# A change to a kernel

A Trainium2 kernel in raw Bass. Each change is traced through the code before it is run; then its result is given, and at the end why.

## The inputs

From the reference program:

~~~python
kernel_name = 'mk_adaln_d1_jaxref_r8_b07b06'
~~~

The reference program's inputs, by name, type and shape:

~~~text
L0_attn_x: float32 [4, 1024, 128]
L0_attn_A_log: float32 [128, 16]
L0_attn_B_param: float32 [128, 16]
L0_attn_C_param: float32 [128, 16]
L0_attn_log_dt: float32 [128]
L0_attn_in_w: float32 [256, 128]
L0_attn_in_b: float32 [256]
L0_attn_out_w: float32 [128, 128]
L0_attn_out_b: float32 [128]
L0_attn_ln_g: float32 [128]
L0_attn_ln_b: float32 [128]
L0_ffn_W_proj: float32 [128, 128]
L0_ffn_b_proj: float32 [128]
L0_ffn_W_gate: float32 [128, 8]
L0_ffn_W1: float32 [8, 128, 512]
L0_ffn_b1: float32 [8, 512]
L0_ffn_ln1_g: float32 [8, 512]
L0_ffn_ln1_b: float32 [8, 512]
L0_ffn_W2: float32 [8, 512, 128]
L0_ffn_b2: float32 [8, 128]
L0_ffn_ln_g: float32 [128]
L0_ffn_ln_b: float32 [128]
L0_c: float32 [4, 128]
L0_wmod: float32 [128, 768]
~~~

## The kernel

This version passes the check below. Parts that the changes do not touch are left out, as marked.

~~~python
import concourse.bass as bass
from concourse import mybir
from contextlib import ExitStack
FP32 = mybir.dt.float32
BF16 = mybir.dt.bfloat16
I32 = mybir.dt.int32
ALU = mybir.AluOpType
ACT = mybir.ActivationFunctionType
AX = mybir.AxisListType
P = 128
B, L, D = 4, 1024, 128
NS = 16
IC = L // P
NT = B * IC
HT = IC // 2
N = B * L
E, H = 8, 512
KC = H // P
CAPACITY = int(2.0 * N / E)
MAX_TILES = N // P + E - 1
QD = 32
JQ = P // QD
LN_EPS = 1e-5
LOG_LO = -18.420680743952367
PJ = D + E
RING = 3
AHEAD = 5
TRING = 6
class Steps:
    def __init__(self, eng, sem):
        self.eng, self.sem, self.base, self.n = eng, sem, 0, 0
    def mark(self, ins):
        ins.then_inc(self.sem, 1)
        self.n += 1
        return self.now()
    def now(self):
        return self.base + self.n
    def settle(self, upto=None):
        self.eng.wait_ge(self.sem, self.now() if upto is None else upto)
    def enter(self, i, per):
        self.start, self.per = self.base + self.n, per
        self.base, self.n = self.start + i * per, 0
    def leave(self, rounds):
        assert self.n == self.per, (self.n, self.per)
        self.base, self.n = self.start + rounds * self.per, 0
def adaln_program(nc, x, A_log, B_param, C_param, log_dt, in_w, in_b, out_w, out_b, ln_g, ln_b,
                  W_proj, b_proj, W_gate, W1, b1, ln1_g, ln1_b, W2, b2, f_ln_g, f_ln_b, c, wmod, out):
    k_pad = nc.dram_tensor("k_pad", [D, 2 * P], FP32, kind="Internal").ap()
    la_rows = nc.dram_tensor("la_rows", [D, NS], FP32, kind="Internal").ap()
    xf_rows = nc.dram_tensor("xf_rows", [N, D], FP32, kind="Internal").ap()
    y_rows = nc.dram_tensor("y_rows", [N, D], FP32, kind="Internal").ap()
    ctx = ExitStack()
    with ctx:
        def sb(name, shape, dt=FP32):
            return ctx.enter_context(nc.sbuf_tensor(name, shape, dt))
        def sem(name):
            return ctx.enter_context(nc.semaphore(name))
        X = sb("X", [P, B, IC, D])
        Hh = sb("Hh", [P, B, IC, D])
        U = sb("U", [P, IC, B, D])
        Z = sb("Z", [P, IC, B, D])
        BIG = sb("BIG", [P, TRING * 4 * JQ * P])
        T = BIG[:, :].rearrange("p (s g j r) -> p s g j r", s=TRING, g=4, j=JQ)
        W1s = BIG[:, 0:E * H].rearrange("p (e h) -> p e h", e=E)
        W2s = BIG[:, E * H:2 * E * H].rearrange("p (e k d) -> p e k d", e=E, k=KC)
        SBk = sb("SBk", [P, QD, JQ, IC * B])
        V = sb("V", [P, QD, P])
        Wst = sb("Wst", [P, (D + 1) * NS])
        XF = U[:, :, :, :].rearrange("p a b d -> p (a b) d")
        KN = SBk[:, 0:NS].rearrange("p g j m -> p g (j m)")
        NR = sb("NR", [P, IC, D])
        NTt = sb("NTt", [P, IC, P])
        YT2 = V[:, 0:IC, :]
        YS = sb("YS", [P, 2, 4, P])
        St = sb("St", [P, IC, QD, B])
        Stmp = sb("Stmp", [P, QD, B])
        MOD = sb("MOD", [P, B, 4, D])
        GT = YS[:, 0]
        GT2 = YS[:, 1]
        GL = sb("GL", [P, B, D])
        GLB = sb("GLB", [P, B, D])
# ... lines 82 to 86 left out
        AL = sb("AL", [P, NS])
        BP = sb("BP", [P, NS])
        CP = sb("CP", [P, NS])
        LD = sb("LD", [P, 1])
        EA = sb("EA", [P, NS])
        DT = sb("DT", [P, 1])
        LA32 = sb("LA32", [P, QD])
        CB32 = sb("CB32", [P, QD])
        LAT = sb("LAT", [P, QD])
        CBT = sb("CBT", [P, QD])
        AQ = sb("AQ", [P, QD])
        KP = sb("KP", [P, 2 * P])
# ... lines 99 to 117 left out
        WPG = sb("WPG", [P, PJ])
        WPB = sb("WPB", [P, B, PJ])
        row_in = sb("row_in", [3, 2 * D])
        row_out = sb("row_out", [3, D])
        row_pj = sb("row_pj", [3, PJ])
        row_pb = sb("row_pb", [3, B * PJ])
        part_in = sb("part_in", [3, 2 * D], BF16)
        part_out = sb("part_out", [3, D], BF16)
        part_pb = sb("part_pb", [3, B * PJ], BF16)
# ... lines 127 to 135 left out
        BR = BIG[0:3, 2 * E * H:2 * E * H + (E * H + E * D) // 2].bitcast(BF16)
# ... lines 137 to 146 left out
        LG = flat_w[:, 0:NT * E].rearrange("p (t e) -> p t e", e=E)
# ... lines 148 to 172 left out
        OR = flat_s[:, 0:NT * P // 2].bitcast(BF16).rearrange("p (t r) -> p t r", t=NT)
        OT = flat_s[:, NT * P // 2:NT * P // 2 + NT * 3 * MAX_TILES // 2].bitcast(BF16).rearrange(
# ... lines 175 to 185 left out
        NH = flat_v[:, 0:RING * H].rearrange("p (u h) -> p u h", u=RING)
        AT = flat_v[:, RING * H:2 * RING * H].rearrange("p (u k q) -> p u k q", u=RING, k=KC)
        XG = flat_v[:, 2 * RING * H:2 * RING * H + RING * D].rearrange("p (u d) -> p u d", u=RING)
        XT = flat_v[:, 2 * RING * H + RING * D:2 * RING * (H + D)].rearrange("p (u d) -> p u d", u=RING)
        FO = flat_w[:, NT * E:NT * E + RING * D].rearrange("p (u d) -> p u d", u=RING)
# ... lines 191 to 194 left out
        PS = ctx.enter_context(nc.psum_tensor("PS", [P, 8, 512], FP32))
# ... lines 196 to 218 left out
        s_aq = sem("chunk_decay_ready")
# ... lines 220 to 224 left out
        s_me = sem("modulation_copied")
# ... lines 226 to 228 left out
        s_wge = sem("router_weight_copied")
        s_r2 = sem("projection_bias_products")
        s_r2e = sem("projection_weights_ready")
        s_gl = sem("final_gates_ready")
        s_b3 = sem("bias_parts_ready")
# ... lines 234 to 237 left out
        s_vh = sem("modulated_variances_ready")
        s_rh = sem("modulated_rstds_ready")
        s_nb = sem("norm_shifts_ready")
        s_var1 = sem("hidden_variance_ready")
        s_rsd1 = sem("hidden_rstd_ready")
        s_n = sem("norm_rows_ready")
        s_tp = sem("rows_transposed")
        s_nt = sem("transposes_copied")
        s_uz = sem("in_products")
        s_uze = sem("in_products_used")
        s_sin = sem("chunk_inputs")
        s_st = sem("chunk_states_ready")
        s_sbd = sem("block_states_ready")
        s_in = sem("conv_inside_done")
        s_y = sem("conv_bank_done")
        s_ys = sem("conv_bank_copied")
        s_yt = sem("conv_bank_transposed")
        s_yz = sem("gated_bank_ready")
        s_tp2 = sem("gated_rows_transposed")
        s_nt2 = sem("gated_transposes_copied")
        s_op = sem("out_products")
        s_tp3 = sem("norm2_rows_transposed")
        s_nt3 = sem("norm2_transposes_copied")
        s_pj = sem("projections")
        s_pje = sem("projections_copied")
        s_xf = sem("projected_rows_in_dram")
        s_w12 = sem("expert_weights_loaded")
        s_yzr = sem("expert_rows_zeroed")
        s_m = sem("assignment_ready")
        s_cnt = sem("counts_ready")
# ... lines 268 to 273 left out
        s_g = [sem(f"rows_gathered{u}") for u in range(RING)]
        s_xp = sem("gathered_transposed")
        s_xt = sem("gathered_transpose_copied")
        s_h = sem("hidden_ready")
        s_nh = sem("hidden_normed")
        s_hp = sem("hidden_transposed")
        s_a = sem("gelu_ready")
        s_o = sem("expert_out")
        s_f = sem("expert_rows_ready")
        s_sc = [sem(f"rows_scattered{u}") for u in range(RING)]
        s_x1 = sem("x1_ready")
        s_x1b = sem("x1_shifted")
        s_yl = [sem(f"expert_rows_loaded{b}") for b in range(B)]
        s_res = sem("result_ready")
        s_out = sem("result_stored")
        s_dve = sem("dve_steps")
        s_pool = sem("pool_steps")
        def pb_product(b):
            return PS[0:3, 0, 0:PJ] if b == B - 1 else PS[0:3, 1, 64 + b * PJ:64 + b * PJ + PJ]
        def bc(ap, shape):
            return ap.to_broadcast(shape)
        block = ctx.enter_context(nc.Block())
        @block.sync
        def _(sp):
            with nc.allow_non_contiguous_dma("small vectors"):
                for dst, src in ((AL[:], A_log), (LD[:], log_dt.rearrange("(d a) -> d a", a=1)),
                                 (BP[:], B_param), (CP[:], C_param)):
                    sp.dma_start(dst, src).then_inc(s_ssm, 16)
                for b in range(B):
                    sp.dma_start(X[:, b], x[b].rearrange("(i p) d -> p i d", p=P)).then_inc(s_x if b else s_x0, 16)
                for dst, src in ((outw, out_w), (wpr[:], W_proj), (wgt[:], W_gate),
                                 (bpc[:], b_proj.rearrange("(d a) -> d a", a=1)),
                                 (lngc[:], ln_g.rearrange("(d a) -> d a", a=1)),
                                 (lnbc[:], ln_b.rearrange("(d a) -> d a", a=1)),
                                 (row_in[:], bass.AP(tensor=in_b.tensor, offset=0, ap=[[0, 3], [1, 2 * D]])),
                                 (row_out[:], bass.AP(tensor=out_b.tensor, offset=0, ap=[[0, 3], [1, D]])),
                                 (row_pj[:, 0:D], bass.AP(tensor=b_proj.tensor, offset=0, ap=[[0, 3], [1, D]]))):
                    sp.dma_start(dst, src).then_inc(s_w, 16)
            sp.wait_ge(s_la, 1)
            sp.dma_start(la_rows, LA32[:, 0:NS]).then_inc(s_ld, 16)
            sp.wait_ge(s_ld, 16)
            sp.dma_start(Wst[:, 0:D * NS],
                         bass.AP(tensor=la_rows.tensor, offset=0, ap=[[0, P], [1, D * NS]])).then_inc(s_lb, 16)
            sp.wait_ge(s_kp, 1)
            sp.dma_start(k_pad, KP[:]).then_inc(s_kd, 16)
            for dst, src in ((gb1[:, 0, :], ln1_g.rearrange("e (k p) -> (e k) p", p=P)),
                             (gb1[:, 1, :], ln1_b.rearrange("e (k p) -> (e k) p", p=P)),
                             (b1n[:], b1.rearrange("e (k p) -> (e k) p", p=P)), (b2n[:], b2)):
                sp.dma_start(dst, src).then_inc(s_e, 16)
            for m, src in enumerate((f_ln_g, f_ln_b)):
                sp.dma_start(lngb[:, m, :], bass.AP(tensor=src.tensor, offset=0, ap=[[0, P], [1, D]])
                             ).then_inc(s_bc, 16)
            def toeplitz(k):
                for j in range(JQ):
                    src = bass.AP(tensor=k_pad.tensor, offset=(QD * j + 4 * k) * 2 * P,
                                  ap=[[1, P], [2 * P, 4], [1, P]])
                    sp.dma_start(T[:, k % TRING, :, j, :], src).then_inc(s_t[k], 16)
            sp.wait_ge(s_kd, 16)
            for k in range(TRING):
                toeplitz(k)
            sp.wait_ge(s_sbz, 2 * B)
            sp.dma_start(y_rows.rearrange("(p t) d -> p (t d)", p=P),
                         SBk[:].rearrange("p g j m -> p (g j m)")).then_inc(s_yzr, 16)
            for k in range(TRING, 8):
                sp.wait_ge(s_in, k - TRING + 1)
                toeplitz(k)
            sp.wait_ge(s_y, 8)
            sp.dma_start(W1s, W1.rearrange("e d h -> d e h")).then_inc(s_w12, 16)
            sp.dma_start(W2s, W2.rearrange("e (k q) d -> q e k d", q=P)).then_inc(s_w12, 16)
            sp.wait_ge(s_b3, 2)
            for q in range(3):
                sp.dma_start(BR1[q:q + 1].rearrange("p e h -> p (e h)"), b1p[:, q, :]).then_inc(s_br, 16)
                sp.dma_start(BR2[q:q + 1].rearrange("p e d -> p (e d)"), b2p[:, q, :]).then_inc(s_br, 16)
            for b in range(B):
                sp.wait_ge(s_pje, 2 * b + 2)
                sp.dma_start(xf_rows[b * L:(b + 1) * L].rearrange("(i p) d -> p i d", p=P),
                             XF[:, b * IC:(b + 1) * IC, :]).then_inc(s_xf, 16)
            for u in range(RING):
                sp.wait_ge(s_sc[u], 16 * (MAX_TILES // RING))
            for b in range(B):
                sp.dma_start(U[:, b * 2:(b + 1) * 2].rearrange("p a b d -> p (a b) d"),
                             y_rows[b * L:(b + 1) * L].rearrange("(i p) d -> p i d", p=P)).then_inc(s_yl[b], 16)
            for b in range(B):
                sp.wait_ge(s_res, b + 1)
                sp.dma_start(out[b].rearrange("(i p) d -> p i d", p=P), Hh[:, b]).then_inc(s_out, 16)
            sp.wait_ge(s_out, 16 * B)
        @block.gpsimd
        def _(pool):
            g = nc.gpsimd
            step = Steps(pool, s_pool)
            def count_up(dst, n, base, per, channel):
                return g.iota(dst, pattern=[[per, n]], base=base, channel_multiplier=channel,
                              allow_small_or_imprecise_dtypes=True)
            step.mark(g.memset(ident[:], 0.0))
            step.mark(g.memset(onesb[:], 1.0))
            count_up(iota_d[:], P, P - 1, -1, 0)
            count_up(iota_d1[:], P, P, -1, 0)
            count_up(part[:], 1, 0, 0, 1)
# ... lines 372 to 377 left out
            g.memset(ones3[:], 1.0).then_inc(s_one, 1)
            pool.wait_ge(s_iota, 1)
            pool.wait_ge(s_one, 1)
            pool.wait_ge(s_la, 2)
            def v_exponents(c):
                n = QD // 4
                g.tensor_tensor(V[:, c * n:c * n + n, :], bc(iota_d1[:].unsqueeze(1), [P, n, P]),
                                bc(LAT[:, c * n:c * n + n].unsqueeze(2), [P, n, P]), ALU.mult).then_inc(s_vl, 1)
            def rstd(w, h, ready, done, count):
                pool.wait_ge(ready, count)
                g.tensor_tensor(rs[:, w, h, :], ve[:, w, h, :], half[:, 0:HT], ALU.pow).then_inc(done, 1)
            def zero_states(q):
                n = QD // (2 * B)
                g.memset(SBk[:, n * q:n * q + n].rearrange("p g j m -> p (g j m)"), 0.0).then_inc(s_sbz, 1)
            v_exponents(0)
            v_exponents(1)
# ... lines 394 to 396 left out
            v_exponents(3)
            pool.wait_ge(s_kp, 1)
            zero_states(0)
            def norm_step(q, h, clear):
                if clear:
                    pool.wait_ge(s_n, q - 2)
                rstd(1, 1 - h, s_vh, s_rh, q)
                rstd(0, 1 - h, s_vx, s_rx, q + 2)
                zero_states(q)
            for q in range(1, 2 * B - 1):
                norm_step(q, q % 2, q > 2)
            pool.wait_ge(s_n, 5)
            rstd(1, 0, s_vh, s_rh, 2 * B - 1)
            zero_states(2 * B - 1)
            pool.wait_ge(s_n, 6)
            rstd(1, 1, s_vh, s_rh, 2 * B)
            count_up(iota_b[:], P, 0, 1, 0)
# ... lines 414 to 422 left out
            g.affine_select(out=lower[:], in_=onesb[:], pattern=[[1, P]], compare_op=ALU.is_gt, fill=0.0,
                            base=0, channel_multiplier=-1).then_inc(s_one, 1)
            pool.wait_ge(s_gl, 1)
            for q in range(2 * B):
                pool.wait_ge(s_n, 2 * B + q - 1)
                rstd(1, q % 2, s_vh, s_rh, 2 * B + q + 1)
                b, t = q // 2, HT * (q % 2)
                g.tensor_tensor(Hh[:, b, t:t + HT], X[:, b, t:t + HT], bc(GLB[:, b:b + 1, :], [P, HT, D]),
                                ALU.add).then_inc(s_x1b, 1)
            pool.wait_ge(s_idx, 1)
            pool.wait_ge(s_xf, 16 * B)
            pool.wait_ge(s_yzr, 16)
            def gather(t):
                u = t % RING
                if t >= RING:
                    pool.wait_ge(s_xp, t - RING + 1)
                pool.indirect_dma_start(out=XG[:, u, :], out_offset=None, in_=xf_rows,
                                        in_offset=bass.IndirectOffsetOnAxis(ap=idgi[:, t:t + 1], axis=0),
                                        bounds_check=N - 1, oob_is_err=False).then_inc(s_g[u], 16)
            def scatter(t):
                pool.wait_ge(s_f, t + 1)
                pool.indirect_dma_start(out=y_rows, out_offset=bass.IndirectOffsetOnAxis(ap=idsi[:, t:t + 1], axis=0),
                                        in_=FO[:, t % RING, :], in_offset=None,
                                        bounds_check=N - 1, oob_is_err=False).then_inc(s_sc[t % RING], 16)
            for t in range(AHEAD):
                gather(t)
            for t in range(MAX_TILES + RING + 1):
                if t < MAX_TILES + RING:
                    pool.wait_ge(s_var1, t + 1)
                    g.tensor_tensor(rs1[:, t % RING, :], ve1[:, t % RING, :], half[:, 0:2],
                                    ALU.pow).then_inc(s_rsd1, 1)
                if t + AHEAD < MAX_TILES:
                    gather(t + AHEAD)
                if t > RING:
                    scatter(t - RING - 1)
        @block.scalar
        def _(act):
            a = nc.scalar
            with nc.allow_non_contiguous_dma("c transposed"):
                act.dma_start(cT[:], c.rearrange("b d -> d b")).then_inc(s_c, 16)
            act.dma_start(wm, wmod.rearrange("k (m d) -> k m d", m=6)).then_inc(s_wm, 16)
            act.dma_start(inw, in_w.rearrange("(a p) d -> p a d", p=P)).then_inc(s_w0, 16)
            act.wait_ge(s_ssm, 64)
            a.activation(EA[:], AL[:], ACT.Exp)
            a.activation(DT[:], LD[:], ACT.Exp).then_inc(s_ea, 1)
            act.wait_ge(s_c, 16)
            a.activation(scT[:], cT[:], ACT.Silu).then_inc(s_silu, 1)
            act.wait_ge(s_kl, 1)
            a.activation(KN, KN, ACT.Exp).then_inc(s_ke, 1)
            act.wait_ge(s_ptr, 1)
            a.copy(inwT[:], PS[:, 0, 0:2 * D])
            a.copy(outwT[:], PS[:, 0, 2 * D:3 * D])
            a.copy(wprT, PS[:, 0, 3 * D:4 * D]).then_inc(s_etr, 1)
            for b in range(B):
                act.wait_ge(s_mod, b + 1)
# ... lines 478 to 480 left out
            act.wait_ge(s_mod, B + 1)
            a.copy(MOD[:, :, 3, :], PS[:, 6, :].rearrange("p (b d) -> p b d", b=B)).then_inc(s_me, 1)
            a.activation(AQ[:], LAT[:], ACT.Exp, scale=float(P)).then_inc(s_aq, 1)
            act.wait_ge(s_lb, 16)
            a.activation(Wst[:, 0:D * NS], Wst[:, 0:D * NS], ACT.Exp,
# ... lines 486 to 488 left out
            def tiles(buf, b, h):
                return buf[:, bass.ds(b, 1), HT * h:HT * h + HT, :].rearrange("p a i d -> p (a i) d")
            def normed(src, b, h, before, turned, clear):
                q = 2 * b + h
                act.wait_ge(s_nb, before + q + 1)
                if clear:
                    act.wait_ge(turned, q - 1)
                for i in range(HT):
                    last = a.activation(NR[:, HT * h + i, :], tiles(src, b, h)[:, i, :], ACT.Identity,
                                        bias=nb[:, h, i:i + 1], scale=rs[:, 1, h, i:i + 1])
                last.then_inc(s_n, 1)
            def turned(b, h):
                act.wait_ge(s_tp, 2 * b + h + 1)
                a.copy(NTt[:, HT * h:HT * h + HT, :], PS[:, h, :]).then_inc(s_nt, 1)
            def split_uz(b, h):
                act.wait_ge(s_uz, 2 * b + h + 1)
                src = PS[:, 2 + 2 * h:4 + 2 * h, :].rearrange("p k (a c) -> p (k a) c", a=2)
                a.copy(U[:, HT * h:HT * h + HT, bass.ds(b, 1), :].rearrange("p i a d -> p (i a) d"), src[:, :, 0:D])
                a.activation(Z[:, HT * h:HT * h + HT, bass.ds(b, 1), :].rearrange("p i a d -> p (i a) d"),
                             src[:, :, D:2 * D], ACT.Silu).then_inc(s_uze, 1)
            act.wait_ge(s_r1, 1)
            normed(Hh, 0, 0, 0, s_tp, False)
            turned(0, 0)
            normed(Hh, 0, 1, 0, s_tp, False)
            split_uz(0, 0)
            turned(0, 1)
            with nc.scalar.Fori(1, B) as b:
                normed(Hh, b, 0, 0, s_tp, True)
                split_uz(b - 1, 1)
                turned(b, 0)
                normed(Hh, b, 1, 0, s_tp, True)
                split_uz(b, 0)
                turned(b, 1)
            split_uz(B - 1, 1)
            act.wait_ge(s_ptr, 2)
            a.copy(gb1T[:].rearrange("p m e k -> p (m e k)"), PS[:, 1, 0:2 * QD]).then_inc(s_etr, 1)
            act.wait_ge(s_st, 1)
            act.wait_ge(s_yzr, 16)
            for j in (2, 3):
                a.copy(SBk[QD * j:QD * j + QD, :, j, :].rearrange("p g (i b) -> p i g b", b=B),
                       St[QD * j:QD * j + QD]).then_inc(s_sbd, 1)
            for k in range(8):
                act.wait_ge(s_y, k + 1)
                if k >= 2:
                    act.wait_ge(s_yt, k - 1)
                dst = YS[:, k % 2, :, P - 1:P]
                dst = bass.AP(tensor=dst.tensor, offset=dst.offset, ap=[*dst.ap[:-1], [-1, P]])
                a.copy(dst, PS[:, k, :].rearrange("p (g q) -> p g q", g=4)).then_inc(s_ys, 1)
            def gated(q):
                h = q % 2
                act.wait_ge(s_tp2, q + 1)
                if q >= 2:
                    act.wait_ge(s_op, q - 1)
                a.copy(YT2[:, HT * h:HT * h + HT, :], PS[:, h, :]).then_inc(s_nt2, 1)
            def projected(q):
                act.wait_ge(s_pj, q + 1)
                src = PS[:, 6:8, :].rearrange("p k (a c) -> p (k a) c", a=2)
                a.copy(XF[:, HT * q:HT * q + HT, :], src[:, :, 0:D])
                a.copy(LG[:, HT * q:HT * q + HT, :], src[:, :, D:PJ]).then_inc(s_pje, 1)
            def turned2(q):
                h = q % 2
                act.wait_ge(s_tp3, q + 1)
                a.copy(NTt[:, HT * h:HT * h + HT, :], PS[:, 4 + h, :]).then_inc(s_nt3, 1)
            gated(0)
            for q in range(2 * B + 3):
# ... lines 554 to 563 left out
            def copy_xt(t, u, first):
                act.wait_ge(s_xp, t + 1)
                if not first:
                    act.wait_ge(s_h, t - RING + 1)
                a.copy(XT[:, u, :], PS[:, 4, 0:P]).then_inc(s_xt, 1)
            def gelu(t, u, first):
                e = act.value_load(texpi[0:1, bass.ds(t, 1)], min_val=0, max_val=E - 1)
                act.wait_ge(s_hp, t + 1)
                if not first:
                    act.wait_ge(s_o, t - RING + 1)
                for k in range(KC):
                    a.activation(AT[:, u, k, :], PS[:, 3, P * k:P * k + P], ACT.Gelu,
                                 bias=gb1T[:, 1, bass.ds(e, 1), k],
                                 scale=gb1T[:, 0, bass.ds(e, 1), k]).then_inc(s_a, 1)
# ... lines 578 to 590 left out
        def _(dve):
# ... lines 592 to 612 left out
            def tiles(buf, b, h):
                return buf[:, bass.ds(b, 1), HT * h:HT * h + HT, :].rearrange("p a i d -> p (a i) d")
            def row_stats(src, w, h):
                c = 4 * w + 2 * h
                v.memset(tick[:, c:c + 1], 0.0)
                for i in range(HT):
                    last = v.bn_stats(st[:, w, h, i, :], src[:, i, :])
                return last
            def row_means(w, h):
                c = 4 * w + 2 * h + 1
                v.memset(tick[:, c:c + 1], 0.0)
                for i in range(HT):
                    last = v.bn_aggr(mv[:, w, h, i, :], st[:, w, h, i, :])
                return last
            def row_vars(w, h):
                return v.tensor_scalar(ve[:, w, h, :], mv[:, w, h, :, 1], LN_EPS, None, ALU.add)
            def shifts(h):
                return v.scalar_tensor_tensor(nb[:, h, :], mv[:, 1, h, :, 0], -1.0, rs[:, 1, h, :],
                                              ALU.mult, ALU.mult)
            def modulate(b, h, first=False, last=False):
# ... lines 633 to 664 left out
                step.mark(row_stats(dst, 1, h))
            def three_parts(row, part_row, tmp):
                for m in range(2):
                    step.mark(v.tensor_copy(tmp, row))
                    step.settle()
                    step.mark(v.scalar_tensor_tensor(row, tmp, below[:, m:m + 1], row, ALU.mult, ALU.add))
                    step.settle()
                return v.tensor_copy(part_row, row)
# ... lines 673 to 682 left out
            step.settle()
            v.tensor_reduce(KP[:, 0:P], KN.rearrange("p n l -> p l n"), AX.X, ALU.add).then_inc(s_kp, 1)
            modulate(0, 0, first=True)
            dve.wait_ge(s_w, 144)
# ... lines 687 to 690 left out
            step.settle()
            three_parts(row_in[:], part_in[:], part_in[:]).then_inc(s_r1e, 1)
            dve.wait_ge(s_x, 16 * (B - 1))
            dve.wait_ge(s_me, B)
# ... lines 695 to 703 left out
            row_vars(1, 1).then_inc(s_vh, 1)
            dve.wait_ge(s_rh, 2 * B)
            shifts(1).then_inc(s_nb, 1)
            step.mark(v.tensor_copy(cbsT[:, 0, :], PS[:, 7, 256:260]))
            step.mark(v.tensor_scalar(cbsT[:, 1, :], PS[:, 7, 260:264], 1.0, None, ALU.add))
            step.mark(v.tensor_copy(WPG[:, 0:D], wpr[:]))
            step.mark(v.tensor_copy(WPG[:, D:PJ], PS[:, 7, 264:272]))
            step.mark(v.tensor_copy(row_pj[:, D:PJ], PS[0:3, 7, 272:280]))
            step.settle()
            for b in range(B):
                last = v.tensor_scalar(WPB[:, b, :], WPG[:], cbsT[:, 1, b:b + 1], None, ALU.mult)
            last.then_inc(s_wge, 1)
            dve.wait_ge(s_r2, 1)
            for b in range(B):
                last = v.tensor_tensor(row_pb[:, b * PJ:b * PJ + PJ], row_pj[:],
                                       pb_product(b), ALU.add)
            step.mark(last)
            step.settle()
            step.mark(three_parts(row_out[:], part_out[:], part_out[:]))
            three_parts(row_pb[:], part_pb[:], part_pb[:]).then_inc(s_r2e, 1)
            dve.wait_ge(s_me, B + 1)
            for m in (2, 3):
                step.mark(v.scalar_tensor_tensor(GT, MOD[:, :, m, :], -1.0, MOD[:, :, m, :], ALU.mult, ALU.max))
                step.mark(v.tensor_scalar(GT2, MOD[:, :, m, :], 0.0, 2.0, ALU.is_ge, ALU.mult))
                step.settle()
                step.mark(v.tensor_scalar(GT2, GT2, -1.0, None, ALU.add))
                step.mark(v.tensor_scalar(GT, GT, 0.25, None, ALU.max))
                step.settle()
                step.mark(v.tensor_tensor(MOD[:, :, m, :], GT, GT2, ALU.mult))
                step.settle()
            dve.wait_ge(s_bc, 32)
            v.tensor_tensor(GL[:], MOD[:, :, 3, :], bc(lngb[:, 0:1, :], [P, B, D]), ALU.mult)
            v.tensor_tensor(GLB[:], MOD[:, :, 3, :], bc(lngb[:, 1:2, :], [P, B, D]), ALU.mult).then_inc(s_gl, 1)
            dve.wait_ge(s_e, 64)
            for nat, rest, parts in ((b1n, b1r, b1p), (b2n, b2r, b2p)):
                step.mark(v.tensor_copy(parts[:, 0, :], nat[:]))
                step.settle()
                step.mark(v.tensor_tensor(rest[:], nat[:], parts[:, 0, :], ALU.subtract))
                step.settle()
                step.mark(v.tensor_copy(parts[:, 1, :], rest[:]))
                step.settle()
                step.mark(v.tensor_tensor(rest[:], rest[:], parts[:, 1, :], ALU.subtract))
                step.settle()
                v.tensor_copy(parts[:, 2, :], rest[:]).then_inc(s_b3, 1)
            step.mark(v.memset(St[:, 0], 0.0))
            dve.wait_ge(s_aq, 1)
            dve.wait_ge(s_sin, 2)
            sin = PS[:, 6:8, :].rearrange("p k (g i b) -> p i (k g) b", i=IC, b=B)
            step.settle()
            step.mark(v.tensor_copy(St[:, 1], sin[:, 0]))
            step.settle()
            for i in range(1, IC - 1):
                step.mark(v.tensor_tensor(Stmp[:], St[:, i], bc(AQ[:].unsqueeze(2), [P, QD, B]), ALU.mult))
                step.settle()
                last = v.tensor_tensor(St[:, i + 1], Stmp[:], sin[:, i], ALU.add)
                if i < IC - 2:
                    step.mark(last)
                    step.settle()
            step.mark(last)
            step.settle()
            v.tensor_tensor(St[:].rearrange("p i g b -> p g i b"), St[:].rearrange("p i g b -> p g i b"),
                            bc(CBT[:].unsqueeze(2).unsqueeze(3), [P, QD, IC, B]), ALU.mult).then_inc(s_st, 1)
            dve.wait_ge(s_st, 1)
            dve.wait_ge(s_yzr, 16)
            for j in (0, 1):
                v.tensor_copy(SBk[QD * j:QD * j + QD, :, j, :].rearrange("p g (i b) -> p i g b", b=B),
                              St[QD * j:QD * j + QD]).then_inc(s_sbd, 1)
            for k in range(8):
                dve.wait_ge(s_yt, k + 1)
                zk = Z[:].rearrange("p i b (j g) -> p g j (i b)", g=QD)[:, 4 * k:4 * k + 4]
                src = PS[:, k, :].rearrange("p (g j m) -> p g j m", g=4, j=JQ)
                for g4 in range(4):
                    last = v.tensor_tensor(zk[:, g4], src[:, g4], zk[:, g4], ALU.mult)
                last.then_inc(s_yz, 1)
            def mixer_out(b, h, first=False):
                q, o = 2 * b + h, 1 - h
                hb, xb = tiles(Hh, b, h), tiles(X, b, h)
                before = step.now()
                dve.wait_ge(s_op, q + 1)
                summed = step.mark(v.tensor_tensor(hb, PS[:, 2 + h, :].rearrange("p (i d) -> p i d", d=D), hb,
                                                   ALU.add))
                if not first:
                    step.settle(before)
                    means = step.mark(row_means(1, o))
                step.settle(summed)
                clipped = step.mark(v.tensor_scalar(hb, hb, 10.0, -10.0, ALU.min, ALU.max))
                if not first:
                    step.settle(means)
                    row_vars(1, o).then_inc(s_vh, 1)
                step.settle(clipped)
                gated = step.mark(v.tensor_tensor(hb, hb, bc(MOD[:, bass.ds(b, 1), 2, :], [P, HT, D]), ALU.mult))
                step.settle(gated)
                v.tensor_tensor(xb, xb, hb, ALU.add).then_inc(s_x1, 1)
                if not first:
                    dve.wait_ge(s_rh, 2 * B + q)
# ... lines 799 to 883 left out
            for c4 in range(4):
                v.tensor_tensor(OR[:, n * c4:n * c4 + n], bc(iota_b[:].unsqueeze(1), [P, n, P]),
                                bc(rowb[:, n * c4:n * c4 + n].unsqueeze(2), [P, n, P]), ALU.is_equal).then_inc(s_oh, 1)
                if c4 == 0:
                    dve.wait_ge(s_ot, 1)
# ... lines 889 to 902 left out
            def expert_step(t, u, rounds=None):
                static = isinstance(t, int)
                hidden, rows = not static or t < MAX_TILES, not static or RING <= t < MAX_TILES + RING
                stats = hidden or rows
                pairs = slice(0, 2) if hidden and rows else slice(0, 1) if hidden else slice(1, 2)
                if hidden:
                    dve.wait_ge(s_h, t + 1)
                    last = v.bn_stats(st1[:, u, 0, :], PS[:, u, :])
                if rows:
                    dve.wait_ge(s_o, t - RING + 1)
                    last = v.bn_stats(st1[:, u, 1, :], PS[:, 5 + u, 0:D])
                if stats:
                    step.mark(last)
                if not static or 1 <= t <= MAX_TILES:
                    dve.wait_ge(s_rsd1, t)
                    if not static or t > RING:
                        dve.wait_ge(s_hp, t - RING)
                    w = (u - 1) % RING
                    v.tensor_scalar(NH[:, w, :], PS[:, w, :], mv1[:, w, 0, 0:1], rs1[:, w, 0:1],
                                    ALU.subtract, ALU.mult).then_inc(s_nh, 1)
                if stats:
                    step.settle()
                    v.memset(tick[:, 0:1], 0.0)
                    for q in (0, 1)[pairs]:
                        last = v.bn_aggr(mv1[:, u, q, :], st1[:, u, q, :])
                    step.mark(last)
                if not static or t > RING:
                    w = (u - 1) % RING
                    dve.wait_ge(s_rsd1, t)
                    if rounds is not None:
                        dve.wait_ge(s_sc[w], 16 * rounds)
                    v.tensor_scalar(FO[:, w, :], PS[:, 5 + w, 0:D], mv1[:, w, 1, 0:1], rs1[:, w, 1:2],
                                    ALU.subtract, ALU.mult).then_inc(s_f, 1)
                if stats:
                    step.settle()
                    v.tensor_scalar(ve1[:, u, pairs], mv1[:, u, pairs, 1], LN_EPS, None, ALU.add).then_inc(s_var1, 1)
            step.mark(v.memset(ve1[:], 1.0))
            step.settle()
            def rounds_at(t):
                done = (t - RING - 1) // RING
                return done if done > 0 else None
            for t in range(3 * RING):
                expert_step(t, t % RING, rounds_at(t))
            with nc.vector.Fori(3, MAX_TILES // RING) as i:
                step.enter(i - 3, 2 * RING)
                for u in range(RING):
                    expert_step(RING * i + u, u, i - 1 if u else i - 2)
                step.leave(MAX_TILES // RING - 3)
            for t in range(MAX_TILES, MAX_TILES + RING + 1):
                expert_step(t, t % RING, rounds_at(t))
            dve.wait_ge(s_x1b, 2 * B)
            for b in range(B):
                yb = U[:, b * 2:(b + 1) * 2].rearrange("p a b d -> p (a b) d")
                dve.wait_ge(s_yl[b], 16)
                step.mark(v.tensor_tensor(yb, yb, bc(GL[:, b:b + 1, :], [P, IC, D]), ALU.mult))
                step.settle()
                v.tensor_tensor(Hh[:, b], Hh[:, b], yb, ALU.add).then_inc(s_res, 1)
        @block.tensor
        def _(pe):
            m = nc.tensor
            pe.wait_ge(s_id, 1)
            pe.wait_ge(s_w0, 16)
            m.transpose(PS[:, 0, 0:D], inw[:, 0, :], ident[:])
            m.transpose(PS[:, 0, D:2 * D], inw[:, 1, :], ident[:])
            pe.wait_ge(s_silu, 1)
            pe.wait_ge(s_wm, 16)
            wmf = wm.rearrange("p m d -> p (m d)")
            for b in range(B):
                m.matmul(PS[:, 2 + b, 0:3 * D], bc(scT[:, b:b + 1], [P, P]), wmf[:, 0:3 * D],
                         start=True, stop=True).then_inc(s_mod, 1)
                if b == 0:
# ... lines 974 to 976 left out
            for b in range(B):
                last = m.matmul(PS[:, 6, b * D:b * D + D], bc(scT[:, b:b + 1], [P, P]), wm[:, 5, :],
                                start=True, stop=True)
            last.then_inc(s_mod, 1)
# ... lines 981 to 984 left out
            m.matmul(PS[:, 7, 264:272], wprT, wgt[:], start=True, stop=True)
            m.matmul(PS[0:3, 7, 272:280], bc(bpc[:], [P, 3]), wgt[:], start=True, stop=True).then_inc(s_r1, 1)
            def rows_turn(h, q):
                pe.wait_ge(s_n, q + 1)
                for i in range(HT):
                    last = m.transpose(PS[:, h, P * i:P * i + P], NR[:, HT * h + i, :], ident[:])
                last.then_inc(s_tp, 1)
            def in_products(h, q, clear):
                pe.wait_ge(s_nt, q + 1)
                if clear:
                    pe.wait_ge(s_uze, q - 1)
                for i in range(HT):
                    dst = PS[:, 2 + 2 * h + i // 2, i % 2 * 256:i % 2 * 256 + 256]
                    m.matmul(dst, NTt[:, HT * h + i, :], inwG[:], start=True, stop=False)
                    last = m.matmul(dst, ones3[:], part_in[:], start=False, stop=True)
                last.then_inc(s_uz, 1)
# ... lines 1001 to 1016 left out
            for b in range(B):
                last = m.matmul(pb_product(b), bc(cbsT[:, 0, b:b + 1], [P, 3]), WPG[:], start=True, stop=True)
            last.then_inc(s_r2, 1)
            pe.wait_ge(s_uze, 2 * B)
            pe.wait_ge(s_wst, 1)
            pe.wait_ge(s_me, B + 1)
            Um = U[:].rearrange("p i b d -> p (i b) d")
            for g in range(QD):
                for j in range(JQ):
                    d = QD * j + g
                    last = m.matmul(PS[QD * j:QD * j + QD, 6 + g // 16, g % 16 * QD:g % 16 * QD + QD],
                                    Wst[:, d * NS:d * NS + QD], Um[:, :, d], start=True, stop=True,
                                    skip_group_check=True)
                if g % 16 == 15:
                    last.then_inc(s_sin, 1)
            pe.wait_ge(s_r2e, 1)
            def inside(k):
                pe.wait_ge(s_t[k], 16 * JQ)
                for g in range(4 * k, 4 * k + 4):
                    for j in range(JQ):
                        last = m.matmul(PS[QD * j:QD * j + QD, k, g % 4 * P:g % 4 * P + P], Um[:, :, QD * j + g],
                                 T[:, k % TRING, g % 4, j, :], start=(g % 4 == 0), stop=False, skip_group_check=True)
                last.then_inc(s_in, 1)
            def between(k):
                for g in range(4 * k, 4 * k + 4):
                    last = m.matmul(PS[:, k, g % 4 * P:g % 4 * P + P], SBk[:, g].rearrange("p j m -> p (j m)"),
                                    V[:, g, :], start=False, stop=True, skip_group_check=True)
                last.then_inc(s_y, 1)
            def back(k):
                pe.wait_ge(s_ys, k + 1)
                for g in range(4):
                    last = m.transpose(PS[:, k, P * g:P * g + P], YS[:, k % 2, g, :], ident[:])
                last.then_inc(s_yt, 1)
            for k in range(6):
                inside(k)
            pe.wait_ge(s_sbd, JQ)
            pe.wait_ge(s_v, 1)
            for k in range(8):
                if k >= 6:
                    inside(k)
                between(k)
                if k:
                    back(k - 1)
            back(7)
            def gated_turn(q):
                for i in range(HT):
                    last = m.transpose(PS[:, q % 2, P * i:P * i + P], Z[:, HT * (q % 2) + i, q // 2, :], ident[:])
                last.then_inc(s_tp2, 1)
            def gated_out(q):
                h = q % 2
                pe.wait_ge(s_nt2, q + 1)
                if q >= 2:
                    pe.wait_ge(s_x1, q - 1)
                for i in range(HT):
                    dst = PS[:, 2 + h, P * i:P * i + P]
                    m.matmul(dst, YT2[:, HT * h + i, :], outwT[:], start=True, stop=False)
                    last = m.matmul(dst, ones3[:], part_out[:], start=False, stop=True)
                last.then_inc(s_op, 1)
            def rows_turn2(q):
                pe.wait_ge(s_n, 2 * B + q + 1)
                for i in range(HT):
                    last = m.transpose(PS[:, 4 + q % 2, P * i:P * i + P], NR[:, HT * (q % 2) + i, :], ident[:])
                last.then_inc(s_tp3, 1)
            def project(q):
                b = q // 2
                pe.wait_ge(s_nt3, q + 1)
                if q:
                    pe.wait_ge(s_pje, q)
                for i in range(HT):
                    dst = PS[:, 6 + i // 2, i % 2 * 256:i % 2 * 256 + PJ]
                    m.matmul(dst, NTt[:, HT * (q % 2) + i, :], WPB[:, b, :], start=True, stop=False)
                    last = m.matmul(dst, ones3[:], part_pb[:, b * PJ:b * PJ + PJ], start=False, stop=True)
                last.then_inc(s_pj, 1)
# ... lines 1090 to 1112 left out
            def rows_in(t, u, rounds):
                pe.wait_ge(s_g[u], 16 * rounds)
                m.transpose(PS[:, 4, 0:P], XG[:, u, :], ident[:]).then_inc(s_xp, 1)
            def experts(i, name):
                regs = [pe.alloc_register(f"experts_{name}{q}") for q in range(2 * RING)]
                pe.load(regs, texpr[0:1, bass.ds(i, 1), 0:2 * RING].rearrange("p a c -> p (a c)"))
                return [pe.snap(r, donate=True, min_val=0, max_val=E - 1) for r in regs]
            def up(t, u, e):
                pe.wait_ge(s_xt, t + 1)
                m.matmul(PS[:, u, :], XT[:, u, :], W1s[:, bass.ds(e, 1), :].rearrange("p a h -> p (a h)"),
                         start=True, stop=False)
                m.matmul(PS[:, u, :], ones3[:], BR1[:, bass.ds(e, 1), :].rearrange("p a h -> p (a h)"),
                         start=False, stop=True).then_inc(s_h, 1)
            def turn(t, u):
                pe.wait_ge(s_nh, t + 1)
                for k in range(KC):
                    last = m.transpose(PS[:, 3, P * k:P * k + P], NH[:, u, P * k:P * k + P], ident[:])
                last.then_inc(s_hp, 1)
            def down(t, u, e, first):
                dst = PS[:, 5 + u, 0:D]
                if not first:
                    pe.wait_ge(s_f, t - RING + 1)
                for k in range(KC):
                    pe.wait_ge(s_a, KC * t + k + 1)
                    m.matmul(dst, AT[:, u, k, :], W2s[:, bass.ds(e, 1), k, :].rearrange("p a d -> p (a d)"),
                             start=(k == 0), stop=False)
                m.matmul(dst, ones3[:], BR2[:, bass.ds(e, 1), :].rearrange("p a d -> p (a d)"),
                         start=False, stop=True).then_inc(s_o, 1)
            def tile_step(t, u, i, e):
                static = isinstance(i, int)
                if not static or t + 2 < MAX_TILES:
                    up(t + 2, (u + 2) % RING, e[u + RING])
                if not static or t + RING < MAX_TILES:
                    rows_in(t + RING, u, i + 2)
                if not static or t >= 1:
                    down(t - 1, (u - 1) % RING, e[u], static and t - 1 < RING)
                turn(t, u)
# ... lines 1150 to 1174 left out
_INS = ['L0_attn_x', 'L0_attn_A_log', 'L0_attn_B_param', 'L0_attn_C_param', 'L0_attn_log_dt', 'L0_attn_in_w',
# ... lines 1176 to 1178 left out
_OUTS = [((4, 1024, 128), 'float32')]
def kernel(**inputs):
# ... lines 1181 to 1186 left out
    for name in _INS:
        a = _np.ascontiguousarray(inputs[name])
        arrays[f"in_{name}_dram"] = a
        args.append(nc.dram_tensor(f"in_{name}_dram", a.shape, _mybir.dt.from_np(a.dtype), kind="ExternalInput").ap())
    for i, (shape, dtype) in enumerate(_OUTS):
        dt = _mybir.dt.from_np(_np.dtype(dtype))
        args.append(nc.dram_tensor(f"out_{i}_dram", shape, dt, kind="ExternalOutput").ap())
# ... lines 1194 to 1198 left out
~~~

## The check

Each version is built for the chip and then run in the instruction-level simulator with its race detector on. The run must end, and the outputs must be finite and agree with the reference within bounds. A version can fail by a data race, a semaphore race, a deadlock, NaN or inf, wrong values, a read of memory that it has not written, or a refusal by the build. The simulator fills memory that was never written with NaN and refuses most reads of bytes that still belong to an earlier tile. The race detector takes semaphore waits and drains, with what follows from them, as order. Queue order serves between TensorE's matmuls and transposes, except in the row-tile case below; on another engine it does not order a compute instruction's write after an earlier compute instruction's read, whatever the distance. It also counts as data races, when nothing orders them, two engines on one PSUM bank and 32-partition quadrant, reads included; two matmuls from different row tiles of one tiling mode into one bank and quadrant; and two Pool instructions in which different Q7 cores both read or both write the same 16 partitions, the cores being counted from each operand's start partition. A wait on an engine's compute instruction covers its earlier compute instructions. Most reads of SBUF or PSUM bytes last written under another tensor's name are refused, padding included.

## Change 1, to the kernel above

~~~diff
--- before.py
+++ after.py
@@ -23,6 +23,7 @@
 LN_EPS = 1e-5
 LOG_LO = -18.420680743952367
 PJ = D + E
+POOL_UNITS = (1, 4)
 RING = 3
 AHEAD = 5
 TRING = 6
@@ -247,7 +248,7 @@
         s_uze = sem("in_products_used")
         s_sin = sem("chunk_inputs")
         s_st = sem("chunk_states_ready")
-        s_sbd = sem("block_states_ready")
+        s_sbd = [sem(f"block_states_ready{c2}") for c2 in range(2)]
         s_in = sem("conv_inside_done")
         s_y = sem("conv_bank_done")
         s_ys = sem("conv_bank_copied")
@@ -283,13 +284,16 @@
         s_sc = [sem(f"rows_scattered{u}") for u in range(RING)]
         s_x1 = sem("x1_ready")
         s_x1b = sem("x1_shifted")
-        s_yl = [sem(f"expert_rows_loaded{b}") for b in range(B)]
-        s_res = sem("result_ready")
+        s_yl = [sem(f"expert_rows_loaded{q}") for q in range(2 * B)]
+        s_fm = sem("pool_final_product")
+        s_res = [sem(f"result_ready{q}") for q in range(2 * B)]
         s_out = sem("result_stored")
         s_dve = sem("dve_steps")
         s_pool = sem("pool_steps")
         def pb_product(b):
             return PS[0:3, 0, 0:PJ] if b == B - 1 else PS[0:3, 1, 64 + b * PJ:64 + b * PJ + PJ]
+        def final_rows(q):
+            return U[:, q]
         def bc(ap, shape):
             return ap.to_broadcast(shape)
         block = ctx.enter_context(nc.Block())
@@ -350,13 +354,15 @@
                              XF[:, b * IC:(b + 1) * IC, :]).then_inc(s_xf, 16)
             for u in range(RING):
                 sp.wait_ge(s_sc[u], 16 * (MAX_TILES // RING))
-            for b in range(B):
-                sp.dma_start(U[:, b * 2:(b + 1) * 2].rearrange("p a b d -> p (a b) d"),
-                             y_rows[b * L:(b + 1) * L].rearrange("(i p) d -> p i d", p=P)).then_inc(s_yl[b], 16)
-            for b in range(B):
-                sp.wait_ge(s_res, b + 1)
-                sp.dma_start(out[b].rearrange("(i p) d -> p i d", p=P), Hh[:, b]).then_inc(s_out, 16)
-            sp.wait_ge(s_out, 16 * B)
+            for q in range(2 * B):
+                sp.dma_start(final_rows(q), y_rows[q * HT * P:(q + 1) * HT * P].rearrange("(i p) d -> p i d", p=P)
+                             ).then_inc(s_yl[q], 16)
+            for q in range(2 * B):
+                sp.wait_ge(s_res[q], 1)
+                b, i = q // 2, HT * (q % 2)
+                sp.dma_start(out[b, i * P:(i + HT) * P].rearrange("(i p) d -> p i d", p=P),
+                             Hh[:, b, i:i + HT]).then_inc(s_out, 16)
+            sp.wait_ge(s_out, 16 * 2 * B)
         @block.gpsimd
         def _(pool):
             g = nc.gpsimd
@@ -455,6 +461,13 @@
                     gather(t + AHEAD)
                 if t > RING:
                     scatter(t - RING - 1)
+            for n, q in enumerate(POOL_UNITS):
+                pool.wait_ge(s_yl[q], 16)
+                yb = final_rows(q)
+                g.tensor_tensor(yb, yb, bc(GL[:, q // 2:q // 2 + 1, :], [P, HT, D]), ALU.mult).then_inc(s_fm, 1)
+                pool.wait_ge(s_fm, n + 1)
+                hb = Hh[:, q // 2, HT * (q % 2):HT * (q % 2) + HT]
+                g.tensor_tensor(hb, hb, yb, ALU.add).then_inc(s_res[q], 1)
         @block.scalar
         def _(act):
             a = nc.scalar
@@ -522,11 +535,13 @@
             split_uz(B - 1, 1)
             act.wait_ge(s_ptr, 2)
             a.copy(gb1T[:].rearrange("p m e k -> p (m e k)"), PS[:, 1, 0:2 * QD]).then_inc(s_etr, 1)
-            act.wait_ge(s_st, 1)
             act.wait_ge(s_yzr, 16)
-            for j in (2, 3):
-                a.copy(SBk[QD * j:QD * j + QD, :, j, :].rearrange("p g (i b) -> p i g b", b=B),
-                       St[QD * j:QD * j + QD]).then_inc(s_sbd, 1)
+            for c2 in range(2):
+                act.wait_ge(s_st, c2 + 1)
+                half_g = slice(16 * c2, 16 * c2 + 16)
+                for j in (2, 3):
+                    a.copy(SBk[QD * j:QD * j + QD, half_g, j, :].rearrange("p g (i b) -> p i g b", b=B),
+                           St[QD * j:QD * j + QD, :, half_g]).then_inc(s_sbd[c2], 1)
             for k in range(8):
                 act.wait_ge(s_y, k + 1)
                 if k >= 2:
@@ -721,6 +736,29 @@
             step.settle()
             step.mark(three_parts(row_out[:], part_out[:], part_out[:]))
             three_parts(row_pb[:], part_pb[:], part_pb[:]).then_inc(s_r2e, 1)
+            step.mark(v.memset(St[:, 0], 0.0))
+            dve.wait_ge(s_aq, 1)
+            for c2 in range(2):
+                dve.wait_ge(s_sin, c2 + 1)
+                half_g = slice(16 * c2, 16 * c2 + 16)
+                sin = PS[:, 6 + c2, :].rearrange("p (g i b) -> p i g b", i=IC, b=B)
+                S, decay, tmp = St[:, :, half_g], bc(AQ[:, half_g].unsqueeze(2), [P, 16, B]), Stmp[:, half_g]
+                step.mark(v.tensor_copy(S[:, 1], sin[:, 0]))
+                step.settle()
+                for i in range(1, IC - 1):
+                    step.mark(v.tensor_tensor(tmp, S[:, i], decay, ALU.mult))
+                    step.settle()
+                    step.mark(v.tensor_tensor(S[:, i + 1], tmp, sin[:, i], ALU.add))
+                    step.settle()
+                S = S.rearrange("p i g b -> p g i b")
+                v.tensor_tensor(S, S, bc(CBT[:, half_g].unsqueeze(2).unsqueeze(3), [P, 16, IC, B]),
+                                ALU.mult).then_inc(s_st, 1)
+                dve.wait_ge(s_st, c2 + 1)
+                if c2 == 0:
+                    dve.wait_ge(s_yzr, 16)
+                for j in (0, 1):
+                    v.tensor_copy(SBk[QD * j:QD * j + QD, half_g, j, :].rearrange("p g (i b) -> p i g b", b=B),
+                                  St[QD * j:QD * j + QD, :, half_g]).then_inc(s_sbd[c2], 1)
             dve.wait_ge(s_me, B + 1)
             for m in (2, 3):
                 step.mark(v.scalar_tensor_tensor(GT, MOD[:, :, m, :], -1.0, MOD[:, :, m, :], ALU.mult, ALU.max))
@@ -745,29 +783,6 @@
                 step.mark(v.tensor_tensor(rest[:], rest[:], parts[:, 1, :], ALU.subtract))
                 step.settle()
                 v.tensor_copy(parts[:, 2, :], rest[:]).then_inc(s_b3, 1)
-            step.mark(v.memset(St[:, 0], 0.0))
-            dve.wait_ge(s_aq, 1)
-            dve.wait_ge(s_sin, 2)
-            sin = PS[:, 6:8, :].rearrange("p k (g i b) -> p i (k g) b", i=IC, b=B)
-            step.settle()
-            step.mark(v.tensor_copy(St[:, 1], sin[:, 0]))
-            step.settle()
-            for i in range(1, IC - 1):
-                step.mark(v.tensor_tensor(Stmp[:], St[:, i], bc(AQ[:].unsqueeze(2), [P, QD, B]), ALU.mult))
-                step.settle()
-                last = v.tensor_tensor(St[:, i + 1], Stmp[:], sin[:, i], ALU.add)
-                if i < IC - 2:
-                    step.mark(last)
-                    step.settle()
-            step.mark(last)
-            step.settle()
-            v.tensor_tensor(St[:].rearrange("p i g b -> p g i b"), St[:].rearrange("p i g b -> p g i b"),
-                            bc(CBT[:].unsqueeze(2).unsqueeze(3), [P, QD, IC, B]), ALU.mult).then_inc(s_st, 1)
-            dve.wait_ge(s_st, 1)
-            dve.wait_ge(s_yzr, 16)
-            for j in (0, 1):
-                v.tensor_copy(SBk[QD * j:QD * j + QD, :, j, :].rearrange("p g (i b) -> p i g b", b=B),
-                              St[QD * j:QD * j + QD]).then_inc(s_sbd, 1)
             for k in range(8):
                 dve.wait_ge(s_yt, k + 1)
                 zk = Z[:].rearrange("p i b (j g) -> p g j (i b)", g=QD)[:, 4 * k:4 * k + 4]
@@ -951,12 +966,14 @@
             for t in range(MAX_TILES, MAX_TILES + RING + 1):
                 expert_step(t, t % RING, rounds_at(t))
             dve.wait_ge(s_x1b, 2 * B)
-            for b in range(B):
-                yb = U[:, b * 2:(b + 1) * 2].rearrange("p a b d -> p (a b) d")
-                dve.wait_ge(s_yl[b], 16)
-                step.mark(v.tensor_tensor(yb, yb, bc(GL[:, b:b + 1, :], [P, IC, D]), ALU.mult))
+            last_units = [q for q in range(2 * B) if q not in POOL_UNITS]
+            for q in last_units:
+                dve.wait_ge(s_yl[q], 16)
+                yb = final_rows(q)
+                step.mark(v.tensor_tensor(yb, yb, bc(GL[:, q // 2:q // 2 + 1, :], [P, HT, D]), ALU.mult))
                 step.settle()
-                v.tensor_tensor(Hh[:, b], Hh[:, b], yb, ALU.add).then_inc(s_res, 1)
+                hb = Hh[:, q // 2, HT * (q % 2):HT * (q % 2) + HT]
+                v.tensor_tensor(hb, hb, yb, ALU.add).then_inc(s_res[q], 1)
         @block.tensor
         def _(pe):
             m = nc.tensor
@@ -1038,6 +1055,8 @@
                                  T[:, k % TRING, g % 4, j, :], start=(g % 4 == 0), stop=False, skip_group_check=True)
                 last.then_inc(s_in, 1)
             def between(k):
+                if k % 4 == 0:
+                    pe.wait_ge(s_sbd[k // 4], JQ)
                 for g in range(4 * k, 4 * k + 4):
                     last = m.matmul(PS[:, k, g % 4 * P:g % 4 * P + P], SBk[:, g].rearrange("p j m -> p (j m)"),
                                     V[:, g, :], start=False, stop=True, skip_group_check=True)
@@ -1049,7 +1068,6 @@
                 last.then_inc(s_yt, 1)
             for k in range(6):
                 inside(k)
-            pe.wait_ge(s_sbd, JQ)
             pe.wait_ge(s_v, 1)
             for k in range(8):
                 if k >= 6:
~~~

### Trace

1. The hunks in order.
   - `POOL_UNITS = (1, 4)`: a new constant.
   - `s_sbd` becomes two semaphores, one per half of the 32 groups.
   - `s_yl` and `s_res` become eight semaphores each, `s_fm` is new, and `final_rows(q)` is `U[:, q]`.
   - SP: the final loads of U and stores of Hh go in eight units of 512 rows.
   - Pool: a tail computes units 1 and 4 on U, GL and Hh.
   - ACT: SBk copies for j = 2, 3 go in two halves, each after its `s_st` count.
   - DVE: the state recurrence (St, Stmp, PSUM banks 6 and 7, SBk) goes in two halves and moves ahead of the gate block, GL/GLB and the bias parts. The old block is removed.
   - DVE tail: the six units not in `POOL_UNITS`.
   - PE: the wait on `s_sbd` moves from before the loop into `between(k)` at k = 0 and 4.

2. Counts of the new semaphores. Per half, ACT adds 2 (j = 2, 3) and DVE adds 2 (j = 0, 1) to `s_sbd[c2]`. `between` waits for JQ = 4, so all four are needed. `s_st` reaches 1 after half 0 and 2 after half 1; both increments are by DVE, in order. Counts agree.

3. Does half 0 read PSUM while PE writes it? PE marks `s_sin` at g = 15 (bank 6) and g = 31 (bank 7). DVE half 0 reads `PS[:, 6, ...]` after `s_sin` ≥ 1 while PE may still write bank 7: a different bank. `inside(6)` overwrites bank 6 only in trip k = 6, after PE has waited on `s_sbd[1]` in trip 4. That count needs DVE instructions later than both halves' PSUM reads.

4. Hazards inside the recurrence. `memset(St[:, 0])` and the copy to `S[:, 1]` are followed by `step.settle()`. In trip i = 1, tmp = S[1]*decay settles, then S[2] is written and settles; i = 3 and i = 6 behave the same, and S[7] settles before the CBT product. DVE waits on its own `s_st` before reading St into SBk. The halves use disjoint group slices of St, Stmp, AQ and CBT. On ACT, each `s_st` wait precedes the St read, and `s_yzr` precedes SBk writes. No open pair here.

5. Can the move make a cycle? DVE now needs `s_sin` before giving `s_gl` and `s_b3`. PE's printed waits before `s_sin` are `s_uze`, `s_wst`, `s_me`; `s_uze` comes from ACT, whose norm shifts DVE produced earlier. `s_yzr` needs `s_sbz` = 8, and Pool's `zero_states` calls all precede `pool.wait_ge(s_gl, 1)`. SP's wait on `s_b3` comes after `s_y` = 8. Some waits around there are left out; the printed ones form no cycle.

6. The removed block had another role: every DVE instruction ahead of it finished before `s_st` and `s_sbd` were met. Which buffers does the gate block, formerly ahead and now behind, use? `GT = YS[:, 0]` and `GT2 = YS[:, 1]`, each [P, 4, 128]. For m = 2 and m = 3 the block writes GT and GT2, settles, rewrites both, settles, and reads both into MOD. These are the exact bytes of the YS double buffer.

7. Who else writes YS? ACT, in `for k in range(8)`: `act.wait_ge(s_y, k + 1)`, then `a.copy(dst, PS[:, k, :]...)` with dst in `YS[:, k % 2]`. Trip 0 writes the 512 fp32 of GT, trip 1 those of GT2, trip 2 GT again after `s_yt` ≥ 1, and trip 7 GT2.

8. Is there still an order from DVE's gate block to ACT's first copy? `s_y` = 1 comes from `between(0)`. Before it, PE has waited for `s_r2e` (ahead of the moved recurrence), `s_t[0..5]` (SP loads whose waits lead to `s_kd`), `s_v`, and `s_sbd[0]` = 4. Formerly `s_sbd` = 4 included DVE copies issued after the gates, with intervening settles and waits on later DVE instructions. Now all DVE increments of `s_sbd[0]` and `s_sbd[1]` precede the gate block.

   ACT itself waits for `s_yzr`, `s_st` = 1 and 2, then `s_y`. `s_st` = 2 is also before the gates. `s_gl`, the first signal after the gates, is awaited only by Pool in the printed code, before its X + GLB sums; no printed path carries it back to ACT's YS copies. `s_v` belongs to the V values, which need LAT and exponents and not MOD; its producer line is left out, but nothing printed ties it to the gates.

9. Is there an order the other way, from ACT's copies to the gates? DVE's waits between the recurrence and the gate block are only `s_me` ≥ B + 1, already satisfied before `s_sin`, and its own steps. The first DVE wait on the convolution, `dve.wait_ge(s_yt, k + 1)`, stands after the bias parts. So the accesses are unordered both ways: DVE writes and reads YS[:, 0] while ACT may write it. PE's `back(k)` also reads YS for transposes without order against DVE's gate writes.

   In time they are close: once half 1 is signalled, DVE starts the gates almost at once, while PE may already have finished `between(0)` during half 1 and ACT needs only its two SBk copies before writing YS[:, 0]. The engines are independent processors ordered by semaphores, as the Trainium skill's architecture page states, so nothing else separates them. This is a data race on SBUF.

10. The final tail. SP loads unit 1 into `U[:, 1]` from y_rows 512..1023 as four 128-row blocks; Hh[:, 0, 4:8] matches. Unit 4 is b = 2, blocks 0..3. Unit 7 covers rows 3584..4095. `s_yl[q]` = 16 comes from one DMA each. Pool's product is followed by its own wait on `s_fm` = 1, then 2, before the sum. Does Pool's read of Hh follow its earlier X + GLB write? DVE waited on `s_rsd1`, issued later by Pool, and Pool then waits on `s_f`; a wait on a later Pool compute instruction covers the earlier compute instructions. GL is covered by Pool's `s_gl` wait. `s_out` reaches 128 = 16 * 2 * B. The operands are SBUF, legal for Pool.

11. Weighing: the semaphore counts, the PSUM bank use, the recurrence and the tail hold on the printed lines. The moved recurrence releases PE and ACT before DVE has finished with GT and GT2, which alias YS. That unordered overlap exists on every schedule for the race detector and is met in the middle of the run, before any value check at the end. Values could also be wrong, but the race should come first.

Verdict before the run: it fails with a data race (chance of passing: 4 in 100).

### Result

The version failed with a data race.

~~~text
RaceCondition: Single-core race (core 0)
WRITE(YS) without proper synchronization with prior op WRITE(YS) which is DVE instruction #311, but this WRITE is only synchronized with DVE instructions through #308.
Prior Instruction I-2077 : DVE TensorScalarPtr wait:S[modulation_copied]>=5 out=[dt.float32@YS_set:[[1024, 128], [1, 512]]] in=[dt.float32@MOD_set+256:[[2048, 128], [512, 4], [1, 128]], -1, dt.float32@MOD_set+256:[[2048, 128], [512, 4], [1, 128]]] op0=AluOpType.mult reverse0=False op1=AluOpType.max reverse1=False apply_transpose=False is_tensor_scalar_addr=False is_scalar_tensor_tensor=True is_tensor_tensor_scan=False negate_second_output=False  update:S[dve_steps]++1
Current Instruction I-860 : ACT TensorCopy wait:S[conv_bank_done]>=1 out=[dt.float32@YS_set+127:[[1024, 128], [128, 4], [-1, 128]]] in=[dt.float32@PS_set:[[4096, 128], [1, 512]]]  update:S[conv_bank_copied]++1
~~~

## Trying a fix

Steps 6 to 9 found this. Prior I-2077, DVE #311, is the m = 2 gate write to `GT`; current I-860 is ACT's k = 0 copy into `YS[:, 0]`, ordered only through DVE #308. A repair can carry DVE's last `GT`/`GT2` access to ACT; `s_gl` does.

~~~diff
--- before.py
+++ after.py
@@ -543,4 +543,5 @@
                     a.copy(SBk[QD * j:QD * j + QD, half_g, j, :].rearrange("p g (i b) -> p i g b", b=B),
                            St[QD * j:QD * j + QD, :, half_g]).then_inc(s_sbd[c2], 1)
+            act.wait_ge(s_gl, 1)
             for k in range(8):
                 act.wait_ge(s_y, k + 1)
~~~

`s_gl` is raised once, after both gate rounds, so the wait orders every `GT` and `GT2` access before all YS copies, and PE's reads follow through `s_ys`. DVE needs only `s_me`, `s_bc` and its own steps to reach it, and ACT has already given its `s_sbd` counts, so no cycle appears. The remaining risk is a left-out alias used by the bias parts, or a fault in the final tail that the race hid. Chance of passing: 87 in 100.

The patched version passed the check.

The pass shows, for the simulator, that the one wait closes the race and that the check finds no second fault; it was not run on a chip. It cures the fault and keeps the whole change. ACT's YS copies give up overlap with the gates and, as `s_gl` follows them, GL and GLB. A PE wait on `s_gl` before `between(0)` would also serve. "DVE needs only `s_me`, `s_bc` and its own steps" holds from the recurrence's end; before it come `s_aq`, `s_sin` and `s_yzr`.

## Why change 1 failed

The deciding rule, that only semaphore waits and drains, with what follows from them, order two engines here, comes from the check's description. In the passing kernel the gate block stood before the recurrence, so PE's `pe.wait_ge(s_sbd, JQ)`, and through it `s_y`, carried its end to ACT. On a chip, by the Trainium skill's architecture page, the engines run in parallel and semaphores order them, so gate values or convolution rows could be overwritten.

The trace in hindsight. The forecast of a data race was right, and steps 6 to 9 decided it. Recounted: `s_sbd[c2]` gets two increments from ACT and two from DVE, making 4; `s_out` reaches 128. Steps 5 and 8 leaned partly on left-out lines, among them the producer of `s_v`; the message settles step 8. Step 5's list of PE's printed waits before `s_sin` is not complete: `s_id`, `s_w0`, `s_silu` and `s_wm`, among others, stand earlier. The doubts about cycles in step 5 and about the tail in step 10 are settled, for the simulator, by the patched version, which leaves the halved recurrence and the tail as they were: it ends, so `s_gl` and `s_b3` are both given with the recurrence ahead of them.

To carry over. When a block with semaphore increments is moved ahead of other work on its engine, list the scratch views that work uses, find the buffers they alias, and check that every conflicting access by another engine, read or write, is still ordered against that work: where it comes later, its waits must lead back to the last instruction of that work whose access to the buffer conflicts with it (for a read of SBUF, the last write), or, where that is a compute instruction, to a later compute instruction or drain on the same engine.
